# A change to a kernel

A Trainium2 kernel in raw Bass. Each change is traced through the code before it is run; then its result is given, and at the end why.

## The kernel

This version passes the check below. Parts that the changes do not touch are left out, as marked.

~~~python
from contextlib import ExitStack
import concourse.bass as bass
from concourse import mybir
ALU = mybir.AluOpType
ACT = mybir.ActivationFunctionType
F32 = mybir.dt.float32
BF16 = mybir.dt.bfloat16
I32 = mybir.dt.int32
U8 = mybir.dt.uint8
AX = mybir.AxisListType.X
SLOTS = 20
RING = 5
QG = 4
SG = 8
# ... lines 15 to 20 left out
LN_EPS = 1e-5
CLAMP = 1000000.0
AVG_D_LOG = 4.86
NEG_BIG = 1000000000.0
# ... lines 25 to 39 left out
    for layer in reversed(layers):
        rows = [(a, b, a in live, b in live) for a, b in layer if a in live or b in live]
        for a, b, _, _ in rows:
# ... lines 43 to 46 left out
    def __init__(self, eng, sem, per=0, turn=0):
        self.eng, self.sem, self.per, self.turn, self.k = eng, sem, per, turn, 0
# ... lines 49 to 52 left out
    def wait(self, back=0):
        if self.k > back:
            self.eng.wait_ge(self.sem, self.turn * self.per + self.k - back)
    def end(self):
        assert self.per == self.k, (self.per, self.k)
class Turns:
    def __init__(self, sem, per=1):
        self.sem, self.per = sem, per
    def begin(self, eng):
        eng.sem_inc(self.sem, 2 * self.per)
    def wait(self, eng, turn, k=None, behind=0):
        k = self.per if k is None else k
        eng.wait_ge(self.sem, (turn + (2 - behind)) * self.per + k if behind < 2 else turn * self.per + k)
def starts_free(eng, *sems):
    for s in sems:
        eng.sem_inc(s, 1)
def build(nc, x, adj, nodemask, W, out, stop=99):
    B, N, C = x.shape
    assert N == 128 and C == 64 and B % SG == 0
    HID = W["L0_gnn_W1"].shape[1]
    QUADS, SORTS = B // QG, B // SG
    with ExitStack() as ctx:
        def sb(name, shape, dt=F32):
            return ctx.enter_context(nc.sbuf_tensor(name, shape, dt))
        layer_sems = []
        def sem(name):
            layer_sems.append(nc.alloc_semaphore(name=name))
            return layer_sems[-1]
# ... lines 81 to 84 left out
        X = sb("X", [N, B, C])
        H = sb("H", [N, B, C])
        AT = sb("AT", [N, B, N], BF16)
        POS = sb("POS", [N, B, N], BF16)
        PARTS = sb("PARTS", [N, 3, B, C], BF16)
        identf = sb("identf", [N, N])
# ... lines 91 to 96 left out
        mask = sb("mask", [N, B])
# ... lines 98 to 105 left out
        def take(shape, dt=F32):
            size = 1
            for s in shape[1:]:
                size *= s
            words = size if dt == F32 or dt == I32 else size // 2
            a = used[0]
            used[0] += words
            assert used[0] <= ROOM, used[0]
            piece = room[0:shape[0], a:a + words]
            if dt != F32:
                piece = piece.bitcast(dt)
            names = "abcd"[:len(shape) - 1]
            if len(names) > 1:
                piece = piece.rearrange("p (" + " ".join(names) + ") -> p " + " ".join(names),
                                        **{n: s for n, s in zip(names, shape[1:])})
            return piece
        def stage_constants():
            used[0] = 0
            loaded, made, turned = sem("loaded"), sem("made"), sem("turned")
            mrow8, mrow = take([N, N // 4]), take([N, N])
            mrow8 = mrow8.bitcast(U8)
            with nc.psum_tensor("mT", [N, B], F32) as mT, nc.Block() as block:
# ... lines 128 to 274 left out
        centred, squared, var_ready, root_ready, mean_ready, h_ready, norm_step = [
            ctx.enter_context(nc.semaphore(n)) for n in ("centred", "squared", "var", "root", "mean", "h", "norm_step")]
        def stage_norm(n, parts):
            used[0] = 0
            CH = B // 4
# ... lines 280 to 741 left out
            def turns(name, per=1):
                return Turns(sem("pr_" + name), per)
# ... lines 744 to 804 left out
                    def two_quads(q, ahead):
                        add_logs(q, 0)
                        add_logs(q + 1, 1)
                        if ahead:
                            build(q + 2, 0)
                        artanh_over_z(q, 0)
                        artanh_over_z(q + 1, 1)
                        if ahead:
                            build(q + 3, 1)
                        weigh(q, 0)
                        weigh(q + 1, 1)
# ... lines 816 to 820 left out
                    def form(q, u):
                        built.wait(pe, q)
                        for k, t in enumerate(left[u]):
                            if k < 2:
                                copied.wait(pe, q, 4, behind=1)
                            else:
                                copied.wait(pe, q, k - 1)
                            for g in range(QG):
                                mm = nc.tensor.transpose(tp[k % 2][0:R, g, :], t[:, g, 0:R], identf[:])
                            mm.then_inc(turned.sem, 1)
                        copied.wait(pe, q)
                        clamped.wait(pe, q, behind=1)
                        lg.wait(pe, q, 1, behind=2)
                        for k, (o, K) in enumerate(((den, C + 2), (d2, C + 2), (gg[u], C + 3))):
                            for g in range(QG):
                                mm = nc.tensor.matmul(o[:, g, :], turnT[u][k + 1][0:K, g, :], turnT[u][0][0:K, g, :],
                                                      start=True, stop=True)
                            mm.then_inc(formed.sem, 1)
# ... lines 839 to 859 left out
                    def two_quads(q, ahead):
                        for u in range(2):
                            if ahead:
                                form(q + 2 + u, u)
                            turn_weights(q + u, u)
                            sum_neighbours(q + u, u)
# ... lines 866 to 907 left out
                    def two_quads(q, ahead):
                        for part in (logs, roots, artanh_logs):
                            part(q, 0)
                            part(q + 1, 1)
                        for u in range(2):
                            sigmoid(q + u, u)
                            if ahead:
                                copy_columns(q + 2 + u, u)
                            store(q + u, u)
# ... lines 917 to 945 left out
                    def two_quads(q, ahead):
                        for part in (bound, logits):
                            part(q, 0)
                            part(q + 1, 1)
                        for u in range(2):
                            if ahead:
                                clamp(q + 2 + u, u)
                            mask_weights(q + u, u)
# ... lines 954 to 956 left out
        def stage_expmap():
            step_v, pooled, acted = sem("ex_step"), sem("ex_pool"), sem("ex_act")
            cols = [take([N, B]) for _ in range(20)]
            dot, wa, c1, un2, xu, nn, la, th, kk, y2, xy, a1, dn, ca, cb, rn, nr, ff, i1, i2 = cols
            a, u, t, p = [take([N, B, C]) for _ in range(4)]
            S = SUMS[:, :, 0:C]
            bc = [N, B, C]
# ... lines 964 to 1037 left out
        def stage_degrees():
            summed, copied, col, logged = sem("dg_summed"), sem("dg_copied"), sem("dg_col"), sem("dg_logged")
            one, t = take([N, 1]), take([N, B])
            with nc.psum_tensor("dg", [N, B], F32) as dg, nc.Block() as block:
# ... lines 1042 to 1068 left out
        def load_pna():
            loaded = sem("pna_loaded")
            with nc.Block() as block:
                @block.sync
                def _(sp):
# ... lines 1074 to 1082 left out
                    sp.dma_start(bias[:, 2 * C:3 * C], W["L2_gnn_b_post"].partition_broadcast(N)).then_inc(loaded, 16)
                    sp.wait_ge(loaded, 160)
# ... lines 1085 to 1087 left out
        def stage_neighbour_terms():
            staged, turned, turn_copied, formed, q_ready, hi, r1, mid, r2, lo = [sem("nt_" + n) for n in (
                "staged", "turned", "turn_copied", "formed", "q_ready", "hi", "r1", "mid", "r2", "lo")]
            h4, hT, Q, ra, rb = take([N, QG, C]), take([N, 2, N]), take([N, QG, C]), take([N, QG, C]), take([N, QG, C])
            pt = [take([N, QG, C], BF16) for _ in range(2)]
            with ExitStack() as ps:
                tp = ps.enter_context(nc.psum_tensor("nt_tp", [N, 2, N], F32))
# ... lines 1095 to 1097 left out
                def _(pool):
                    with pool.Fori(0, QUADS) as q:
                        quad = bass.ds(q * QG, QG)
                        pool.wait_ge(turned, q + 1)
                        nc.gpsimd.tensor_copy(h4, H[:, quad, :]).then_inc(staged, 1)
                        pool.wait_ge(hi, q + 1)
                        nc.gpsimd.tensor_tensor(ra, Q, pt[0], ALU.subtract).then_inc(r1, 1)
                        pool.wait_ge(mid, q + 1)
                        nc.gpsimd.tensor_tensor(rb, ra, pt[1], ALU.subtract).then_inc(r2, 1)
                @block.tensor
                def _(pe):
                    starts_free(pe, turned)
                    with pe.Fori(0, QUADS) as q:
                        pe.wait_ge(staged, q + 1)
                        pe.wait_ge(turn_copied, q + 1)
# ... lines 1113 to 1115 left out
                        mm.then_inc(turned, 1)
                        pe.wait_ge(turn_copied, q + 2)
                        pe.wait_ge(q_ready, q + 1)
                        for g in range(QG):
                            side = slice((g % 2) * C, (g % 2) * C + C)
                            mm = nc.tensor.matmul(qp[:, g % 2, (g // 2) * C:(g // 2 + 1) * C], hT[side, g // 2, :],
                                                  wcat[side, C:2 * C], start=True, stop=True)
                            mm.then_inc(formed, 1)
                @block.scalar
                def _(act):
                    starts_free(act, turn_copied, q_ready)
                    with act.Fori(0, QUADS) as q:
                        quad = bass.ds(q * QG, QG)
                        act.wait_ge(turned, q + 2)
                        nc.scalar.copy(hT, tp[:]).then_inc(turn_copied, 1)
                        act.wait_ge(formed, q * 4 + 4)
                        act.wait_ge(lo, q + 1)
                        nc.scalar.copy(Q.rearrange("p (a b) c -> p b a c", b=2),
                                       qp[:, :, 0:2 * C].rearrange("p b (a c) -> p b a c", a=2)).then_inc(q_ready, 1)
                        act.wait_ge(q_ready, q + 2)
                        nc.scalar.copy(pt[0], Q).then_inc(hi, 1)
                        act.wait_ge(r1, q + 1)
                        nc.scalar.copy(pt[1], ra).then_inc(mid, 1)
                        act.wait_ge(r2, q + 1)
                        nc.scalar.copy(PARTS[:, 2, quad, :], rb)
                @block.vector
                def _(dve):
                    starts_free(dve, lo)
                    with dve.Fori(0, QUADS) as q:
                        quad = bass.ds(q * QG, QG)
                        dve.wait_ge(hi, q + 1)
                        nc.vector.tensor_copy(PARTS[:, 0, quad, :], pt[0])
                        dve.wait_ge(mid, q + 1)
                        nc.vector.tensor_copy(PARTS[:, 1, quad, :], pt[1]).then_inc(lo, 1)
        def stage_extremes():
# ... lines 1151 to 1158 left out
            with ExitStack() as ps:
                gat = [ps.enter_context(nc.psum_tensor(f"x_gat{b}", [N, SG, C], F32)) for b in range(RING)]
                block = ps.enter_context(nc.Block())
# ... lines 1162 to 1168 left out
                def _(pe):
                    def flip(s, r):
                        k = r % RING
                        pe.wait_ge(maxed, s * SLOTS + r + 1)
                        nc.tensor.matmul(gat[k][:], twice, pad[:, r, bass.ds(s * SG, SG)].unsqueeze(2).broadcast_to([N, SG, C]),
# ... lines 1174 to 1183 left out
                def _(dve):
                    starts_free(dve, minned)
                    with dve.Fori(0, SORTS) as s:
                        top, low = MAXQ[:, bass.ds(s * SG, SG), :], MINQ[:, bass.ds(s * SG, SG), :]
                        ahead = RING - 1
                        for r in range(ahead):
                            hot_slot(dve, s, r, hot, hot_ready, slot_ready)
                        for r in range(SLOTS + 3):
                            if r + ahead < SLOTS:
                                hot_slot(dve, s, r + ahead, hot, hot_ready, slot_ready)
# ... lines 1194 to 1197 left out
                                    nc.vector.tensor_copy(top, gat[k][:]).then_inc(maxed, 1)
                                else:
                                    dve.wait_ge(maxed, s * SLOTS + r)
                                    nc.vector.tensor_tensor(top, top, gat[k][:], ALU.max).then_inc(maxed, 1)
                            if r >= 3:
                                m = r - 3
                                k = m % RING
                                dve.wait_ge(flipped[k], s * TURN + m // RING + 1)
                                if m == 0:
                                    nc.vector.tensor_copy(low, gat[k][:]).then_inc(minned, 1)
                                else:
# ... lines 1209 to 1219 stand in the diff
                tp = ps.enter_context(nc.psum_tensor("pn_tp", [N, 2, 256], F32))
                pq = ps.enter_context(nc.psum_tensor("pn_pq", [N, 2, 512], F32))
                ag = ps.enter_context(nc.psum_tensor("pn_ag", [N, QG, N], F32))
                mt = ps.enter_context(nc.psum_tensor("pn_mt", [N, QG, 2, N], F32))
                jo = ps.enter_context(nc.psum_tensor("pn_jo", [N, 2, 512], F32))
                block = ps.enter_context(nc.Block())
                jv = jo[:, :, 0:6 * C].rearrange("p b (a s c) -> p b a s c", a=2, s=3)
# ... lines 1227 to 1367 stand in the diff
                        sp.dma_start(w0[side:side + C, :], W["L3_gnn_W0"]).then_inc(loaded, 16)
                    for k in range(2):
                        sp.dma_start(wh[:, k, :], W[f"L3_gnn_W{k + 1}"]).then_inc(loaded, 16)
                    sp.dma_start(wo, W["L3_gnn_Wout"]).then_inc(loaded, 16)
                    for k in range(3):
                        sp.dma_start(bb[:, k, :], W[f"L3_gnn_b{k}"].partition_broadcast(N)).then_inc(loaded, 16)
# ... lines 1374 to 1450 stand in the diff
            degree, rdeg, share, amp, att = [take([N, B]) for _ in range(5)]
            wcat, wm, bias = take([N, 3 * C]), take([N, 2, 3, C]), take([N, 3 * C])
            MAXQ, MINQ = take([N, B, C]), take([N, B, C])
            base = used[0]
            for stage in (load_pna, stage_degrees, stage_neighbour_terms, stage_extremes,
                          lambda: stage_general("xg_", False), stage_pna):
                used[0] = base
                stage()
        degree = rdeg = share = amp = att = wcat = wm = bias = MAXQ = MINQ = None
        def stage_attention():
            nonlocal x2, uw, ox, coef, cu, ncu, cox, hcox, selfl, SUMS
            used[0] = 0
            x2, uw, ox, coef, cu, ncu, cox, hcox, selfl = [take([N, B]) for _ in range(9)]
            SUMS = take([N, B, C + 2])
            base = used[0]
            for stage in (stage_columns, stage_pairs, stage_expmap):
                used[0] = base
                stage()
        x2 = uw = ox = coef = cu = ncu = cox = hcox = selfl = SUMS = None
        def stage_store():
            stored = sem("stored")
            with nc.Block() as block:
                @block.sync
                def _(sp):
                    sp.dma_start(out.rearrange("g i c -> i g c"), X[:]).then_inc(stored, 16)
# ... lines 1476 to 1513 left out
~~~

## The check

Each version is built for the chip and then run in the instruction-level simulator with its race detector on. The run must end, and the outputs must be finite and agree with the reference within bounds. A version can fail by a data race, a semaphore race, a deadlock, NaN or inf, wrong values, a read of memory that it has not written, or a refusal by the build. The simulator fills memory that was never written with NaN and refuses most reads of bytes that still belong to an earlier tile.

## Change 1, to the kernel above

~~~diff
--- before.py
+++ after.py
@@ -1209,11 +1209,19 @@
                                     dve.wait_ge(minned, s * SLOTS + m + 1)
                                     nc.vector.tensor_tensor(low, low, gat[k][:], ALU.min).then_inc(minned, 1)
         def stage_pna():
-            sg = {n: sem("pn_" + n) for n in ("staged", "turned", "turn_copied", "formed", "biased", "squared", "atf",
-                                             "agged", "msq", "pools", "root", "dv", "m_turned", "m_copied", "joined", "added")}
-            h4, hT, PQO = take([N, QG, C]), take([N, 2, N]), take([N, QG, 3 * C])
-            QQ, ATf, M4, MT = take([N, QG, C]), take([N, QG, N]), take([N, QG, 4 * C]), take([N, QG, 2, N])
-            m2, q2, pm, sq, vv, mx, mn, o1, o2, o3, o4 = [take([N, QG, C]) for _ in range(11)]
+            def turns(name, per=1):
+                return Turns(sem("pn_" + name), per)
+            staged, turned, copied, formed, biased = turns("staged"), turns("turned"), turns("copied"), turns("formed", QG), turns("biased")
+            squared, widened, summed, scaled, msq = turns("squared"), turns("widened"), turns("summed"), turns("scaled", 2), turns("msq")
+            parts, varied, floored, filled, rooted = turns("parts", 3), turns("varied"), turns("floored"), turns("filled", 4), turns("rooted")
+            m_turned, m_copied, joined, added = turns("m_turned"), turns("m_copied", 2), turns("joined"), turns("added", 5)
+            ready = sem("pn_ready")
+            h4, QQ, m2, q2, pm, sq, vv, mx, mn, o1, o2, o3, o4 = [[take([N, QG, C]) for _ in range(2)] for _ in range(13)]
+            hT = [take([N, 2, N]) for _ in range(2)]
+            PQO = [take([N, QG, 3 * C]) for _ in range(2)]
+            ATf = [take([N, QG, N]) for _ in range(2)]
+            M4 = [take([N, QG, 4 * C]) for _ in range(2)]
+            MT = [take([N, QG, 2, N]) for _ in range(2)]
             eps = take([N, 1])
             bc = [N, QG, C]
             with ExitStack() as ps:
@@ -1227,141 +1235,227 @@
                 @block.gpsimd
                 def _(pool):
                     P = nc.gpsimd
-                    starts_free(pool, sg["pools"])
-                    with pool.Fori(0, QUADS) as q:
+                    def stage(q, u):
+                        turned.wait(pool, q, behind=2)
+                        P.tensor_copy(h4[u], H[:, bass.ds(q * QG, QG), :]).then_inc(staged.sem, 1)
+                    def own_terms(q, u):
                         quad = bass.ds(q * QG, QG)
-                        pool.wait_ge(sg["turned"], q + 1)
-                        P.tensor_copy(h4, H[:, quad, :]).then_inc(sg["staged"], 1)
-                        pool.wait_ge(sg["biased"], q + 1)
-                        pool.wait_ge(sg["dv"], q * 8 + 1)
-                        P.tensor_tensor(pm, PQO[:, :, 0:C], share[:, quad].unsqueeze(2).broadcast_to(bc), ALU.mult).then_inc(sg["pools"], 1)
-                        P.tensor_tensor(mx, PQO[:, :, 0:C], MAXQ[:, quad, :], ALU.add).then_inc(sg["pools"], 1)
-                        P.tensor_tensor(mn, PQO[:, :, 0:C], MINQ[:, quad, :], ALU.add).then_inc(sg["pools"], 1)
-                        pool.wait_ge(sg["msq"], q + 1)
-                        P.tensor_tensor(vv, q2, sq, ALU.subtract).then_inc(sg["pools"], 1)
+                        biased.wait(pool, q)
+                        filled.wait(pool, q, behind=2)
+                        P.tensor_tensor(pm[u], PQO[u][:, :, 0:C], share[:, quad].unsqueeze(2).broadcast_to(bc), ALU.mult).then_inc(parts.sem, 1)
+                        P.tensor_tensor(mx[u], PQO[u][:, :, 0:C], MAXQ[:, quad, :], ALU.add).then_inc(parts.sem, 1)
+                        P.tensor_tensor(mn[u], PQO[u][:, :, 0:C], MINQ[:, quad, :], ALU.add).then_inc(parts.sem, 1)
+                    def variance(q, u):
+                        msq.wait(pool, q)
+                        rooted.wait(pool, q, behind=2)
+                        P.tensor_tensor(vv[u], q2[u], sq[u], ALU.subtract).then_inc(varied.sem, 1)
+                    staged.begin(pool)
+                    parts.begin(pool)
+                    varied.begin(pool)
+                    stage(0, 0)
+                    stage(1, 1)
+                    def two_quads(q, ahead):
+                        for u in range(2):
+                            if ahead:
+                                stage(q + 2 + u, u)
+                        own_terms(q, 0)
+                        own_terms(q + 1, 1)
+                        variance(q, 0)
+                        variance(q + 1, 1)
+                    with pool.Fori(0, QUADS // 2 - 1) as i:
+                        two_quads(i * 2, True)
+                    two_quads(QUADS - 2, False)
                 @block.tensor
                 def _(pe):
-                    starts_free(pe, sg["turned"], sg["agged"], sg["m_turned"], sg["joined"])
-                    with pe.Fori(0, QUADS) as q:
-                        pe.wait_ge(sg["staged"], q + 1)
-                        pe.wait_ge(sg["turn_copied"], q + 1)
+                    def turn(q, u):
+                        staged.wait(pe, q)
+                        copied.wait(pe, q, behind=1)
                         for pair in range(2):
-                            mm = nc.tensor.transpose(tp[:, pair, 0:N], h4[:, 2 * pair:2 * pair + 2, :].rearrange("p g c -> p (g c)"),
+                            mm = nc.tensor.transpose(tp[:, pair, 0:N], h4[u][:, 2 * pair:2 * pair + 2, :].rearrange("p g c -> p (g c)"),
                                                      identf[:])
-                        mm.then_inc(sg["turned"], 1)
-                        pe.wait_ge(sg["turn_copied"], q + 2)
+                        mm.then_inc(turned.sem, 1)
+                    def form(q, u):
+                        copied.wait(pe, q)
+                        biased.wait(pe, q, behind=1)
                         for g in range(QG):
                             side = slice((g % 2) * C, (g % 2) * C + C)
-                            mm = nc.tensor.matmul(pq[:, g % 2, (g // 2) * 3 * C:(g // 2 + 1) * 3 * C], hT[side, g // 2, :],
+                            mm = nc.tensor.matmul(pq[:, g % 2, (g // 2) * 3 * C:(g // 2 + 1) * 3 * C], hT[u][side, g // 2, :],
                                                   wcat[side, :], start=True, stop=True)
-                            mm.then_inc(sg["formed"], 1)
-                        pe.wait_ge(sg["squared"], q + 2)
-                        pe.wait_ge(sg["atf"], q + 2)
-                        pe.wait_ge(sg["biased"], q + 1)
+                            mm.then_inc(formed.sem, 1)
+                    def aggregate(q, u):
+                        squared.wait(pe, q)
+                        widened.wait(pe, q)
+                        scaled.wait(pe, q, behind=1)
                         for g in range(QG):
-                            nc.tensor.matmul(ag[:, g, 0:C], ATf[:, g, :], PQO[:, g, C:2 * C], start=True, stop=True)
-                            mm = nc.tensor.matmul(ag[:, g, C:2 * C], ATf[:, g, :], QQ[:, g, :], start=True, stop=True)
-                        mm.then_inc(sg["agged"], 1)
-                        pe.wait_ge(sg["dv"], q * 8 + 7)
-                        pe.wait_ge(sg["root"], q + 1)
-                        pe.wait_ge(sg["m_copied"], q * 2 + 1)
+                            nc.tensor.matmul(ag[:, g, 0:C], ATf[u][:, g, :], PQO[u][:, g, C:2 * C], start=True, stop=True)
+                            mm = nc.tensor.matmul(ag[:, g, C:2 * C], ATf[u][:, g, :], QQ[u][:, g, :], start=True, stop=True)
+                        mm.then_inc(summed.sem, 1)
+                    def turn_aggregates(q, u):
+                        filled.wait(pe, q)
+                        rooted.wait(pe, q)
+                        m_copied.wait(pe, q, behind=1)
                         for g in range(QG):
                             for k in range(2):
-                                mm = nc.tensor.transpose(mt[:, g, k, :], M4[:, g, k * N:(k + 1) * N], identf[:])
-                        mm.then_inc(sg["m_turned"], 1)
-                        pe.wait_ge(sg["m_copied"], q * 2 + 3)
+                                mm = nc.tensor.transpose(mt[:, g, k, :], M4[u][:, g, k * N:(k + 1) * N], identf[:])
+                        mm.then_inc(m_turned.sem, 1)
+                    def join(q, u):
+                        m_copied.wait(pe, q)
+                        added.wait(pe, q, 3, behind=1)
                         for g in range(QG):
                             for k in range(2):
-                                mm = nc.tensor.matmul(jo[:, g // 2, (g % 2) * 3 * C:(g % 2 + 1) * 3 * C], MT[:, g, k, :],
+                                mm = nc.tensor.matmul(jo[:, g // 2, (g % 2) * 3 * C:(g % 2 + 1) * 3 * C], MT[u][:, g, k, :],
                                                       wm[:, k].rearrange("p s c -> p (s c)"), start=(k == 0), stop=(k == 1))
-                        mm.then_inc(sg["joined"], 1)
+                        mm.then_inc(joined.sem, 1)
+                    for t in (turned, formed, summed, m_turned, joined):
+                        t.begin(pe)
+                    for u in range(2):
+                        turn(u, u)
+                        form(u, u)
+                    def two_quads(q, ahead):
+                        for u in range(2):
+                            aggregate(q + u, u)
+                            if ahead:
+                                turn(q + 2 + u, u)
+                        for u in range(2):
+                            turn_aggregates(q + u, u)
+                            if ahead:
+                                form(q + 2 + u, u)
+                        for u in range(2):
+                            join(q + u, u)
+                    with pe.Fori(0, QUADS // 2 - 1) as i:
+                        two_quads(i * 2, True)
+                    two_quads(QUADS - 2, False)
                 @block.scalar
                 def _(act):
                     S = nc.scalar
-                    starts_free(act, sg["turn_copied"], sg["m_copied"], sg["squared"], sg["atf"])
-                    act.wait_ge(sg["dv"], 1)
-                    nc.scalar.preload_act_table(ACT.Sqrt)
-                    with act.Fori(0, QUADS) as q:
-                        quad = bass.ds(q * QG, QG)
-                        act.wait_ge(sg["turned"], q + 2)
-                        S.copy(hT, tp[:, :, 0:N]).then_inc(sg["turn_copied"], 1)
-                        act.wait_ge(sg["agged"], q + 1)
-                        S.copy(ATf, AT[:, quad, :]).then_inc(sg["atf"], 1)
-                        act.wait_ge(sg["biased"], q + 1)
-                        S.activation(QQ, PQO[:, :, C:2 * C], ACT.Square).then_inc(sg["squared"], 1)
-                        act.wait_ge(sg["dv"], q * 8 + 3)
-                        act.wait_ge(sg["pools"], q * 4 + 1)
-                        S.activation(sq, m2, ACT.Square).then_inc(sg["msq"], 1)
-                        act.wait_ge(sg["dv"], q * 8 + 8)
-                        act.wait_ge(sg["m_turned"], q + 1)
-                        S.activation(M4[:, :, 3 * C:4 * C], vv, ACT.Sqrt, bias=eps).then_inc(sg["root"], 1)
-                        act.wait_ge(sg["m_turned"], q + 2)
-                        act.wait_ge(sg["joined"], q + 1)
+                    def copy_in(q, u):
+                        turned.wait(act, q)
+                        formed.wait(act, q, behind=2)
+                        S.copy(hT[u], tp[:, :, 0:N]).then_inc(copied.sem, 1)
+                    def widen(q, u):
+                        summed.wait(act, q, behind=2)
+                        S.copy(ATf[u], AT[:, bass.ds(q * QG, QG), :]).then_inc(widened.sem, 1)
+                        biased.wait(act, q)
+                        S.activation(QQ[u], PQO[u][:, :, C:2 * C], ACT.Square).then_inc(squared.sem, 1)
+                    def square_mean(q, u):
+                        scaled.wait(act, q)
+                        varied.wait(act, q, behind=2)
+                        S.activation(sq[u], m2[u], ACT.Square).then_inc(msq.sem, 1)
+                    def root(q, u):
+                        floored.wait(act, q)
+                        m_turned.wait(act, q, behind=2)
+                        S.activation(M4[u][:, :, 3 * C:4 * C], vv[u], ACT.Sqrt, bias=eps).then_inc(rooted.sem, 1)
+                    def copy_aggregates(q, u):
+                        m_turned.wait(act, q)
+                        joined.wait(act, q, behind=2)
                         for half in range(2):
-                            S.copy(MT[:, 2 * half:2 * half + 2], mt[:, 2 * half:2 * half + 2]).then_inc(sg["m_copied"], 1)
+                            S.copy(MT[u][:, 2 * half:2 * half + 2], mt[:, 2 * half:2 * half + 2]).then_inc(m_copied.sem, 1)
+                    for t in (copied, widened, squared, msq, rooted, m_copied):
+                        t.begin(act)
+                    act.wait_ge(ready, 1)
+                    S.preload_act_table(ACT.Sqrt)
+                    for u in range(2):
+                        copy_in(u, u)
+                        widen(u, u)
+                    def two_quads(q, ahead):
+                        for u in range(2):
+                            square_mean(q + u, u)
+                            if ahead:
+                                copy_in(q + 2 + u, u)
+                        for u in range(2):
+                            root(q + u, u)
+                            copy_aggregates(q + u, u)
+                            if ahead:
+                                widen(q + 2 + u, u)
+                    with act.Fori(0, QUADS // 2 - 1) as i:
+                        two_quads(i * 2, True)
+                    two_quads(QUADS - 2, False)
                 @block.vector
                 def _(dve):
                     V = nc.vector
-                    dv = sg["dv"]
-                    def wait_dv(q, k):
-                        dve.wait_ge(dv, q * 8 + k + 1)
-                    V.memset(eps, LN_EPS).then_inc(dv, 1)
-                    starts_free(dve, sg["added"])
-                    with dve.Fori(0, QUADS) as q:
+                    def add_bias(q, u):
+                        formed.wait(dve, q)
+                        filled.wait(dve, q, behind=2)
+                        summed.wait(dve, q, behind=2)
+                        V.tensor_tensor(PQO[u].rearrange("p (a b) c -> p b a c", b=2),
+                                        pq[:, :, 0:6 * C].rearrange("p b (a c) -> p b a c", a=2),
+                                        bias.unsqueeze(1).unsqueeze(1).broadcast_to([N, 2, 2, 3 * C]), ALU.add).then_inc(biased.sem, 1)
+                    def scale(q, u):
+                        rb = rdeg[:, bass.ds(q * QG, QG)].unsqueeze(2).broadcast_to(bc)
+                        summed.wait(dve, q)
+                        varied.wait(dve, q, behind=2)
+                        V.tensor_tensor(m2[u], ag[:, :, 0:C], rb, ALU.mult).then_inc(scaled.sem, 1)
+                        V.tensor_tensor(q2[u], ag[:, :, C:2 * C], rb, ALU.mult).then_inc(scaled.sem, 1)
+                    def fill(q, u):
                         quad = bass.ds(q * QG, QG)
-                        dve.wait_ge(sg["formed"], q * 4 + 4)
-                        wait_dv(q, 0)
-                        V.tensor_tensor(PQO.rearrange("p (a b) c -> p b a c", b=2),
-                                        pq[:, :, 0:6 * C].rearrange("p b (a c) -> p b a c", a=2),
-                                        bias.unsqueeze(1).unsqueeze(1).broadcast_to([N, 2, 2, 3 * C]), ALU.add).then_inc(sg["biased"], 1)
-                        dve.wait_ge(sg["agged"], q + 2)
-                        rb = rdeg[:, quad].unsqueeze(2).broadcast_to(bc)
-                        V.tensor_tensor(m2, ag[:, :, 0:C], rb, ALU.mult).then_inc(dv, 1)
-                        V.tensor_tensor(q2, ag[:, :, C:2 * C], rb, ALU.mult).then_inc(dv, 1)
-                        dve.wait_ge(sg["pools"], q * 4 + 4)
-                        wait_dv(q, 2)
-                        dve.wait_ge(sg["m_turned"], q + 1)
-                        V.tensor_tensor(M4[:, :, 0:C], m2, pm, ALU.add).then_inc(dv, 1)
-                        V.tensor_scalar(M4[:, :, C:2 * C], mx, -NEG_BIG, None, ALU.max).then_inc(dv, 1)
-                        V.tensor_scalar(M4[:, :, 2 * C:3 * C], mn, NEG_BIG, None, ALU.min).then_inc(dv, 1)
-                        V.tensor_tensor(o3, PQO[:, :, 2 * C:3 * C], X[:, quad, :], ALU.add).then_inc(dv, 1)
-                        dve.wait_ge(sg["pools"], q * 4 + 5)
-                        V.tensor_scalar(vv, vv, 0.0, None, ALU.max).then_inc(dv, 1)
-                        dve.wait_ge(sg["joined"], q + 2)
-                        o1v, o2v = [o.rearrange("p (b a) c -> p b a c", b=2) for o in (o1, o2)]
-                        ampb = amp[:, quad].rearrange("p (b a) -> p b a", b=2).unsqueeze(3).broadcast_to([N, 2, 2, C])
-                        attb = att[:, quad].rearrange("p (b a) -> p b a", b=2).unsqueeze(3).broadcast_to([N, 2, 2, C])
-                        added = sg["added"]
-                        dve.wait_ge(added, q * 4 + 1)
-                        V.tensor_tensor(o1v, jv[:, :, :, 1, :], ampb, ALU.mult).then_inc(added, 1)
-                        V.tensor_tensor(o2v, jv[:, :, :, 2, :], attb, ALU.mult).then_inc(added, 1)
-                        V.tensor_tensor(o4.rearrange("p (b a) c -> p b a c", b=2), jv[:, :, :, 0, :],
-                                        o3.rearrange("p (b a) c -> p b a c", b=2), ALU.add).then_inc(dv, 1)
-                        dve.wait_ge(added, q * 4 + 3)
-                        V.tensor_tensor(o1, o1, o2, ALU.add).then_inc(added, 1)
-                        dve.wait_ge(added, q * 4 + 4)
-                        wait_dv(q, 8)
-                        V.tensor_tensor(X[:, quad, :], o1, o4, ALU.add).then_inc(added, 1)
+                        parts.wait(dve, q)
+                        scaled.wait(dve, q)
+                        m_turned.wait(dve, q, behind=2)
+                        V.tensor_tensor(M4[u][:, :, 0:C], m2[u], pm[u], ALU.add).then_inc(filled.sem, 1)
+                        V.tensor_scalar(M4[u][:, :, C:2 * C], mx[u], -NEG_BIG, None, ALU.max).then_inc(filled.sem, 1)
+                        V.tensor_scalar(M4[u][:, :, 2 * C:3 * C], mn[u], NEG_BIG, None, ALU.min).then_inc(filled.sem, 1)
+                        added.wait(dve, q, behind=2)
+                        V.tensor_tensor(o3[u], PQO[u][:, :, 2 * C:3 * C], X[:, quad, :], ALU.add).then_inc(filled.sem, 1)
+                        varied.wait(dve, q)
+                        V.tensor_scalar(vv[u], vv[u], 0.0, None, ALU.max).then_inc(floored.sem, 1)
+                    def finish(q, u):
+                        quad = bass.ds(q * QG, QG)
+                        joined.wait(dve, q)
+                        added.wait(dve, q, behind=1)
+                        o1v, o2v, o3v, o4v = [o[u].rearrange("p (b a) c -> p b a c", b=2) for o in (o1, o2, o3, o4)]
+                        ampb, attb = [t[:, quad].rearrange("p (b a) -> p b a", b=2).unsqueeze(3).broadcast_to([N, 2, 2, C])
+                                      for t in (amp, att)]
+                        V.tensor_tensor(o1v, jv[:, :, :, 1, :], ampb, ALU.mult).then_inc(added.sem, 1)
+                        V.tensor_tensor(o2v, jv[:, :, :, 2, :], attb, ALU.mult).then_inc(added.sem, 1)
+                        V.tensor_tensor(o4v, jv[:, :, :, 0, :], o3v, ALU.add).then_inc(added.sem, 1)
+                        added.wait(dve, q, 2)
+                        V.tensor_tensor(o1[u], o1[u], o2[u], ALU.add).then_inc(added.sem, 1)
+                        added.wait(dve, q, 4)
+                        V.tensor_tensor(X[:, quad, :], o1[u], o4[u], ALU.add).then_inc(added.sem, 1)
+                    V.memset(eps, LN_EPS).then_inc(ready, 1)
+                    for t in (biased, scaled, filled, floored, added):
+                        t.begin(dve)
+                    add_bias(0, 0)
+                    add_bias(1, 1)
+                    def two_quads(q, ahead):
+                        for u in range(2):
+                            scale(q + u, u)
+                        for u in range(2):
+                            fill(q + u, u)
+                        for u in range(2):
+                            if ahead:
+                                add_bias(q + 2 + u, u)
+                        for u in range(2):
+                            finish(q + u, u)
+                    with dve.Fori(0, QUADS // 2 - 1) as i:
+                        two_quads(i * 2, True)
+                    two_quads(QUADS - 2, False)
         def stage_gcn():
             HID = W["L3_gnn_W1"].shape[0]
-            loaded = sem("gc_loaded")
-            staged, turned, turn_copied, atf = [sem("gc_" + n) for n in ("staged", "turned", "turn_copied", "atf")]
-            msg_done, msg_ready, agg_done, act_ready, out_done, added = [sem("gc_" + n) for n in (
-                "msg_done", "msg_ready", "agg_done", "act_ready", "out_done", "added")]
-            h4, hT, ATf = take([N, QG, C]), take([N, 2, N]), take([N, QG, N])
-            msg, hid = take([N, QG, HID]), take([N, QG, N])
-            y1, y2 = take([N, QG, C]), take([N, QG, C])
+            LAYERS = 3
+            loaded, even_done = sem("gc_loaded"), sem("gc_even_done")
+            def turns(name, per=1):
+                return Turns(sem("gc_" + name), per)
+            staged, turned, copied = turns("staged"), turns("turned"), turns("copied", 2)
+            messaged, biased, summed, rectified = [[turns(f"{n}{u}_", LAYERS) for u in range(2)]
+                                                   for n in ("messaged", "biased", "summed", "rectified")]
+            joined, added = turns("joined"), turns("added", 3)
+            h4 = [take([N, QG, C]) for _ in range(2)]
+            hT = [take([N, 2, N]) for _ in range(2)]
+            ATf = [take([N, QG, N]) for _ in range(2)]
+            msg = [take([N, QG, HID]) for _ in range(2)]
+            hid = [take([N, QG, N]) for _ in range(2)]
+            y1 = [take([N, QG, C]) for _ in range(2)]
+            y2 = [take([N, QG, C]) for _ in range(2)]
             w0, wh = take([N, HID]), take([N, 2, HID])
             wo, bb, bo = take([N, C]), take([N, 3, HID]), take([N, C])
-            bcm = [N, QG, HID]
             with ExitStack() as ps:
                 tp = ps.enter_context(nc.psum_tensor("gc_tp", [N, 2, 256], F32))
                 m0 = ps.enter_context(nc.psum_tensor("gc_m0", [N, 2, 512], F32))
-                mp = ps.enter_context(nc.psum_tensor("gc_mp", [N, QG, HID], F32))
-                ap = ps.enter_context(nc.psum_tensor("gc_ap", [N, QG, N], F32))
-                op = ps.enter_context(nc.psum_tensor("gc_op", [N, 2, 256], F32))
+                mp = [ps.enter_context(nc.psum_tensor(f"gc_mp{u}", [N, QG, HID], F32)) for u in range(2)]
+                ap = [ps.enter_context(nc.psum_tensor(f"gc_ap{u}", [N, QG, N], F32)) for u in range(2)]
+                op = ps.enter_context(nc.psum_tensor("gc_op", [N, 2 * QG, C], F32))
                 block = ps.enter_context(nc.Block())
-                opv = op[:].rearrange("p a (g c) -> p (a g) c", c=C)[:, 0:QG, :]
                 @block.sync
                 def _(sp):
                     for side in (0, C):
@@ -1374,77 +1468,150 @@
                     sp.dma_start(bo, W["L3_gnn_bout"].partition_broadcast(N)).then_inc(loaded, 16)
                 @block.gpsimd
                 def _(pool):
-                    with pool.Fori(0, QUADS) as q:
-                        pool.wait_ge(turned, q + 1)
-                        nc.gpsimd.tensor_copy(h4, H[:, bass.ds(q * QG, QG), :]).then_inc(staged, 1)
+                    staged.begin(pool)
+                    with pool.Fori(0, QUADS // 2) as i:
+                        for u in range(2):
+                            q = i * 2 + u
+                            turned.wait(pool, q, behind=2)
+                            nc.gpsimd.tensor_copy(h4[u], H[:, bass.ds(q * QG, QG), :]).then_inc(staged.sem, 1)
                 @block.tensor
                 def _(pe):
-                    starts_free(pe, turned, agg_done, out_done)
-                    pe.wait_ge(loaded, 144)
-                    with pe.Fori(0, QUADS) as q:
-                        pe.wait_ge(staged, q + 1)
-                        pe.wait_ge(turn_copied, q + 1)
+                    def turn(i, u):
+                        q = i * 2 + u
+                        staged.wait(pe, q)
+                        copied.wait(pe, q, behind=1)
                         for pair in range(2):
-                            mm = nc.tensor.transpose(tp[:, pair, 0:N], h4[:, 2 * pair:2 * pair + 2, :].rearrange("p g c -> p (g c)"),
+                            mm = nc.tensor.transpose(tp[:, pair, 0:N], h4[u][:, 2 * pair:2 * pair + 2, :].rearrange("p g c -> p (g c)"),
                                                      identf[:])
-                        mm.then_inc(turned, 1)
-                        pe.wait_ge(turn_copied, q + 2)
+                        mm.then_inc(turned.sem, 1)
+                    def first_message(i, u):
+                        q = i * 2 + u
+                        copied.wait(pe, q)
+                        biased[1 - u].wait(pe, i, 1, behind=1 - u)
                         for g in range(QG):
                             side = slice((g % 2) * C, (g % 2) * C + C)
-                            mm = nc.tensor.matmul(m0[:, g % 2, (g // 2) * HID:(g // 2 + 1) * HID], hT[side, g // 2, :],
+                            mm = nc.tensor.matmul(m0[:, g % 2, (g // 2) * HID:(g // 2 + 1) * HID], hT[u][side, g // 2, :],
                                                   w0[side, :], start=True, stop=True)
-                            mm.then_inc(msg_done, 1)
-                        pe.wait_ge(atf, q + 1)
-                        for layer in range(3):
-                            if layer:
-                                for g in range(QG):
-                                    mm = nc.tensor.matmul(mp[:, g, :], hid[:, g, :], wh[:, layer - 1, :], start=True, stop=True)
-                                mm.then_inc(msg_done, 1)
-                            pe.wait_ge(msg_ready, q * 3 + layer + 1)
-                            for g in range(QG):
-                                mm = nc.tensor.matmul(ap[:, g, :], msg[:, g, :], ATf[:, g, :], start=True, stop=True)
-                            mm.then_inc(agg_done, 1)
-                            pe.wait_ge(act_ready, q * 3 + layer + 1)
-                        pe.wait_ge(added, q * 3 + 1)
+                            if g == QG - 2:
+                                mm.then_inc(even_done, 1)
+                        mm.then_inc(messaged[u].sem, 1)
+                    def message(i, u, layer):
+                        q = i * 2 + u
+                        rectified[u].wait(pe, i, layer)
+                        if layer == 1:
+                            biased[u].wait(pe, i, behind=1)
+                        else:
+                            biased[u].wait(pe, i, layer)
                         for g in range(QG):
-                            mm = nc.tensor.matmul(opv[:, g, :], hid[:, g, :], wo, start=True, stop=True)
-                        mm.then_inc(out_done, 1)
+                            mm = nc.tensor.matmul(mp[u][:, g, :], hid[u][:, g, :], wh[:, layer - 1, :], start=True, stop=True)
+                        mm.then_inc(messaged[u].sem, 1)
+                    def aggregate(i, u, layer):
+                        q = i * 2 + u
+                        biased[u].wait(pe, i, layer + 1)
+                        if layer == 0:
+                            rectified[u].wait(pe, i, behind=1)
+                        else:
+                            rectified[u].wait(pe, i, layer)
+                        for g in range(QG):
+                            mm = nc.tensor.matmul(ap[u][:, g, :], msg[u][:, g, :], ATf[u][:, g, :], start=True, stop=True)
+                        mm.then_inc(summed[u].sem, 1)
+                    def join(i, u):
+                        q = i * 2 + u
+                        rectified[u].wait(pe, i)
+                        added.wait(pe, q, 1, behind=1)
+                        for g in range(QG):
+                            mm = nc.tensor.matmul(op[:, g, :], hid[u][:, g, :], wo, start=True, stop=True)
+                        mm.then_inc(joined.sem, 1)
+                    for t in [turned, joined] + messaged + summed:
+                        t.begin(pe)
+                    pe.sem_inc(even_done, 1)
+                    pe.wait_ge(loaded, 144)
+                    turn(0, 0)
+                    turn(0, 1)
+                    def two_quads(i, ahead):
+                        first_message(i, 0)
+                        first_message(i, 1)
+                        if ahead:
+                            turn(i + 1, 0)
+                        aggregate(i, 0, 0)
+                        aggregate(i, 1, 0)
+                        if ahead:
+                            turn(i + 1, 1)
+                        for layer in range(1, LAYERS):
+                            message(i, 0, layer)
+                            message(i, 1, layer)
+                            aggregate(i, 0, layer)
+                            aggregate(i, 1, layer)
+                        join(i, 0)
+                        join(i, 1)
+                    with pe.Fori(0, QUADS // 2 - 1) as i:
+                        two_quads(i, True)
+                    two_quads(QUADS // 2 - 1, False)
                 @block.scalar
                 def _(act):
-                    starts_free(act, turn_copied)
-                    with act.Fori(0, QUADS) as q:
-                        act.wait_ge(turned, q + 2)
-                        nc.scalar.copy(hT, tp[:, :, 0:N]).then_inc(turn_copied, 1)
-                        nc.scalar.copy(ATf, AT[:, bass.ds(q * QG, QG), :]).then_inc(atf, 1)
-                        for layer in range(3):
-                            act.wait_ge(agg_done, q * 3 + layer + 2)
-                            if layer == 0:
-                                act.wait_ge(out_done, q + 1)
-                            nc.scalar.activation(hid, ap[:], ACT.Relu).then_inc(act_ready, 1)
+                    def copy_in(i, u):
+                        q = i * 2 + u
+                        turned.wait(act, q)
+                        messaged[u].wait(act, i, 1, behind=1)
+                        nc.scalar.copy(hT[u], tp[:, :, 0:N]).then_inc(copied.sem, 1)
+                        summed[u].wait(act, i, behind=1)
+                        nc.scalar.copy(ATf[u], AT[:, bass.ds(q * QG, QG), :]).then_inc(copied.sem, 1)
+                    def rectify(i, u, layer):
+                        q = i * 2 + u
+                        summed[u].wait(act, i, layer + 1)
+                        if layer == 0:
+                            joined.wait(act, q, behind=2)
+                        nc.scalar.activation(hid[u], ap[u][:], ACT.Relu).then_inc(rectified[u].sem, 1)
+                    for t in [copied] + rectified:
+                        t.begin(act)
+                    copy_in(0, 0)
+                    copy_in(0, 1)
+                    def two_quads(i, ahead):
+                        for layer in range(LAYERS):
+                            rectify(i, 0, layer)
+                            rectify(i, 1, layer)
+                        if ahead:
+                            copy_in(i + 1, 0)
+                            copy_in(i + 1, 1)
+                    with act.Fori(0, QUADS // 2 - 1) as i:
+                        two_quads(i, True)
+                    two_quads(QUADS // 2 - 1, False)
                 @block.vector
                 def _(dve):
                     V = nc.vector
-                    starts_free(dve, added)
+                    def add_bias(i, u, layer):
+                        q = i * 2 + u
+                        messaged[u].wait(dve, i, layer + 1)
+                        if layer == 0:
+                            dve.wait_ge(even_done, q + 2)
+                            summed[u].wait(dve, i, behind=1)
+                            V.tensor_tensor(msg[u].rearrange("p (a b) c -> p b a c", b=2),
+                                            m0[:, :, 0:2 * HID].rearrange("p b (a c) -> p b a c", a=2),
+                                            bb[:, 0, :].unsqueeze(1).unsqueeze(1).broadcast_to([N, 2, 2, HID]),
+                                            ALU.add).then_inc(biased[u].sem, 1)
+                        else:
+                            summed[u].wait(dve, i, layer)
+                            V.tensor_tensor(msg[u], mp[u][:], bb[:, layer, :].unsqueeze(1).broadcast_to([N, QG, HID]),
+                                            ALU.add).then_inc(biased[u].sem, 1)
+                    def finish(i, u):
+                        q = i * 2 + u
+                        quad = bass.ds(q * QG, QG)
+                        joined.wait(dve, q)
+                        added.wait(dve, q, behind=1)
+                        V.tensor_tensor(y1[u], op[:, 0:QG, :], bo.unsqueeze(1).broadcast_to([N, QG, C]), ALU.add).then_inc(added.sem, 1)
+                        added.wait(dve, q, 1)
+                        V.tensor_tensor(y2[u], y1[u], mask[:, quad].unsqueeze(2).broadcast_to([N, QG, C]), ALU.mult).then_inc(added.sem, 1)
+                        added.wait(dve, q, 2)
+                        V.tensor_tensor(X[:, quad, :], X[:, quad, :], y2[u], ALU.add).then_inc(added.sem, 1)
+                    for t in [added] + biased:
+                        t.begin(dve)
                     dve.wait_ge(loaded, 144)
-                    with dve.Fori(0, QUADS) as q:
-                        quad = bass.ds(q * QG, QG)
-                        for layer in range(3):
-                            dve.wait_ge(msg_done, q * 6 + 4 + layer)
-                            dve.wait_ge(agg_done, q * 3 + layer + 1)
-                            if layer == 0:
-                                V.tensor_tensor(msg.rearrange("p (a b) c -> p b a c", b=2),
-                                                m0[:, :, 0:2 * HID].rearrange("p b (a c) -> p b a c", a=2),
-                                                bb[:, 0, :].unsqueeze(1).unsqueeze(1).broadcast_to([N, 2, 2, HID]),
-                                                ALU.add).then_inc(msg_ready, 1)
-                            else:
-                                V.tensor_tensor(msg, mp[:], bb[:, layer, :].unsqueeze(1).broadcast_to(bcm), ALU.add).then_inc(msg_ready, 1)
-                        dve.wait_ge(out_done, q + 2)
-                        dve.wait_ge(added, q * 3 + 1)
-                        V.tensor_tensor(y1, opv, bo.unsqueeze(1).broadcast_to([N, QG, C]), ALU.add).then_inc(added, 1)
-                        dve.wait_ge(added, q * 3 + 2)
-                        V.tensor_tensor(y2, y1, mask[:, quad].unsqueeze(2).broadcast_to([N, QG, C]), ALU.mult).then_inc(added, 1)
-                        dve.wait_ge(added, q * 3 + 3)
-                        V.tensor_tensor(X[:, quad, :], X[:, quad, :], y2, ALU.add).then_inc(added, 1)
+                    with dve.Fori(0, QUADS // 2) as i:
+                        for layer in range(LAYERS):
+                            add_bias(i, 0, layer)
+                            add_bias(i, 1, layer)
+                        finish(i, 0)
+                        finish(i, 1)
         def stage_aggregation():
             nonlocal degree, rdeg, share, amp, att, wcat, wm, bias, MAXQ, MINQ
             used[0] = 0
~~~

### Trace

**Step 1. Hunks in order.**
- Hunk 1 (`stage_pna` head): the semaphores become `Turns`, `ready` replaces the first `dv` count, and every SBUF scratch tile is doubled by `u`.
- Hunk 2, `stage_pna` engines: Pool, PE, ACT and DVE are rewritten as two-quad bodies with a prologue and an `ahead` flag. PSUM `tp, pq, ag, mt, jo` stay single.
- Hunk 2, `stage_gcn` head: scratch is doubled, `mp` and `ap` become two tensors each, `op` becomes `[N, 2 * QG, C]`, and `even_done` is new. `messaged, biased, summed, rectified` exist per `u`, with 3 counts each; `copied` has 2 counts.
- Hunk 3 (`stage_gcn` engines): Pool, PE, ACT and DVE are rewritten. PE looks ahead with `turn(i + 1, u)`, ACT with `copy_in(i + 1, u)`.

**Step 2. What the helper counts.** `begin` adds `2 * self.per`. `wait` asks for `(turn + (2 - behind)) * self.per + k` when `behind < 2`, else `turn * self.per + k`. With per 1, `behind=0` on turn 0 asks 3 against a start of 2, so the first real increment is needed. `behind=1` asks 2 and `behind=2` asks 1, both met at the start. With per 2, `begin` gives 4, and a full wait one behind on turn q asks (q+1)*2+2.

**Step 3. Space.** PSUM in `stage_gcn`: `tp` 1 bank, `m0` 2, `op` 8*64*4 = 2048 bytes, 1 bank; `mp` and `ap` are two tensors each, one bank apiece at HID 128, so 8 in all. `stage_pna` holds 1+2+1+2+2 = 8 and did so before. `ROOM`, B and HID are not printed, so the SBUF total for the doubled scratch cannot be formed.

**Step 4. PNA prologue.** Does it move? Pool stages 0 and 1. PE `turn(0)` takes `staged` 3, and ACT `copy_in(0)` takes `turned` 3. PE `form(0)` then gives four `formed` counts (8 to 12), and DVE `add_bias(0, 0)` asks 2*4+4 = 12. `turn(1)` needs `copied` of quad 0, already given; `form(1)` needs `biased` of quad 0, given by DVE. ACT `widen(0)` waits on the same bias and then copies quad 1. The prologue runs through.

**Step 5. PNA middle trip, at q.**
- PE `aggregate(q)`, `turn(q+2)`, `aggregate(q+1)`, `turn(q+3)`. The last needs `copied` of q+2.
- ACT gives that second in its body, after `square_mean(q)`, which needs `scaled` of q. DVE `scale(q)` needs `summed` of q, already issued on PE. This closes.
- `turn_aggregates(q)` needs `filled` and `rooted` of q. DVE `fill(q)` needs `parts` and `varied`; Pool supplies them after `msq` of q.
- ACT `widen(q+2)` sits before `root(q+1)` and needs `biased` of q+2. DVE reaches `add_bias(q+2)` after both fills, and PE has `form(q+2)` before `turn_aggregates(q+1)`. No cycle is found.

**Step 6. PNA reuse two quads later.** Is any slot rewritten too early? `PQO[u]` is rewritten after `filled` (Pool's reads lie behind `parts`, and the o3 read is count 4) and `summed` (the Square lies behind it). `m2[u]` waits on `varied` of q-2, which lies behind `msq`; its own fill read was covered by the `filled.wait(dve, q, behind=2)` in `add_bias`. `vv[u]` waits on `rooted`, `M4[u]` on `m_turned`, `MT[u]` on `joined`, `o3[u]` on `added`. `o4` is written as count 3 and read after `added.wait(dve, q, 4)`. `eps` is written before `ready`, which ACT waits on. All are ordered.

**Step 7. GCN first message.** `m0` bank 0 is written by g = 0, 2 from partitions 0-63, and bank 1 by g = 1, 3 from partitions 64-127. `messaged` rides on g = 3 and `even_done` on g = 2; DVE takes both: `dve.wait_ge(even_done, q + 2)`, starting at 1 with one count per quad. Reuse of `m0` for u = 1 waits on `biased[0]` at (i+2)*3+1; for u = 0 on `biased[1]` of the previous trip. Both are sound.

**Step 8. GCN lookahead on PE.** Can `turn(i + 1, 1)` be satisfied where it stands? PE order in `two_quads(i, True)`: first messages, `turn(i + 1, 0)`, `aggregate(i, 0, 0)`, `aggregate(i, 1, 0)`, `turn(i + 1, 1)`, then layers 1 and 2.

Take i = 0. `turn(1, 0)` has q = 2 and `copied.wait(pe, q, behind=1)` asks 3*2+2 = 8. ACT's prologue copied quads 0 and 1: 4+2+2 = 8. It passes, and PE writes `tp` for quad 2.

`turn(1, 1)` has q = 3 and asks 4*2+2 = 10. The two missing counts come from `copy_in(1, 0)`, quad 2.

**Step 9. When ACT gives them.** ACT's body runs the whole loop `for layer in range(LAYERS)` with both `rectify` calls, and only then `if ahead: copy_in(i + 1, 0)`. `rectify(0, 0, 0)` asks `summed[0]` 2*3+1 = 7, and gets it from the layer 0 aggregate (6+1). `rectify(0, 1, 0)` likewise.

`rectify(0, 0, 1)` asks `summed[0]` 8. That count comes from `aggregate(0, 0, 1)`, which stands on PE after `turn(1, 1)`. PE waits for `copied` 10 and ACT waits for `summed[0]` 8, each behind the other in an in-order stream.

**Step 10. Is there another source?** `copied.sem` is incremented only by the two copies in `copy_in` and by `begin`. `summed[0].sem` is incremented only by `aggregate` and `begin`. DVE, in `add_bias(0, 0, 1)`, asks `messaged[0]` 8, also from PE past the blocked point. Pool adds nothing. PE's pull-ahead of weight loads does not move a matmul past another, per the Trainium skill's TensorE page. The cycle stands.

**Step 11. Does the looping body run?** The range of `pe.Fori(0, QUADS // 2 - 1)` is empty only for B = 8. B is not printed, but the two-quad loops and B-wide batching point to more than 8. For any larger B, trip 0 hangs.

**Step 12. Remaining GCN places.** `hid[u]` is rewritten at layer 0 behind `joined` two quads back. `op` reuse waits on count 1 of `added` for the previous quad. `hT[u]` reuse lies behind the bias chain and so behind `even_done`. No race is seen there.

**Step 13. Weighing.** The PNA stage appears sound. The GCN stage has a certain cycle on every schedule: PE at `turn(1, 1)` needing `copied` 10 with 8 present, ACT at `rectify(0, 0, 1)` needing `summed[0]` 8 with 7 present. An SBUF refusal is only a possibility that cannot be totalled. The forecast is a deadlock.

Verdict before the run: it deadlocks (chance of passing: 4 in 100).

### Result

The version deadlocked.

~~~text
DeadlockException: Deadlock detected!
simulate(): machine quiescent with 11 timeline(s) still parked — deadlock:
  Core 0: PE waits for ACT, ACT waits for PE.
  The program has branches, so an instruction said to be still to come may never run.
  Core 0: PE is stuck at I-7921 (Matmult, kernel.py:1484): gc_copied (Sem174) is 8 and must be >= 10. ACT I-8141 (TensorCopy, kernel.py:1556) would add 1, but comes 7 instructions after I-8124, where ACT is stuck; 3 more instructions would add to it.
  Core 0: ACT is stuck at I-8124 (Activation, kernel.py:1564): gc_summed0_ (Sem179) is 7 and must be >= 8. PE I-7904 (Matmult, kernel.py:1516) adds 1 on each pass of its loop, and PE is stuck in that loop at I-7921; 5 more instructions would add to it.
  Core 0: PL is stuck at I-8698 (FusedRegOps, just before kernel.py:1476): gc_turned (Sem173) is 5 and must be >= 6. PE I-7896 (Matmult, kernel.py:1484) adds 1 on each pass of its loop, and PE is stuck in that loop at I-7921; 1 more instruction would add to it.
  Core 0: SP is stuck at I-8312 (EventSemaphore, just before kernel.py:1642): barrier_Pool
~~~

## Trying a fix

Steps 8 to 10: PE at `turn(1, 1)` has `gc_copied` 8 against 10, ACT at `rectify(0, 0, 1)` has `gc_summed0_` 7 against 8. The ATf copy needs all three aggregates, so `turn(i + 1, 1)` must follow them on PE; moving ACT's whole `copy_in` up would still cycle.

~~~diff
--- before.py
+++ after.py
@@ -1536,6 +1536,4 @@
                         aggregate(i, 0, 0)
                         aggregate(i, 1, 0)
-                        if ahead:
-                            turn(i + 1, 1)
                         for layer in range(1, LAYERS):
                             message(i, 0, layer)
@@ -1545,4 +1543,6 @@
                         join(i, 0)
                         join(i, 1)
+                        if ahead:
+                            turn(i + 1, 1)
                     with pe.Fori(0, QUADS // 2 - 1) as i:
                         two_quads(i, True)
~~~

PE now issues layers 1 and 2 and both joins first, so ACT finishes its rectify calls and reaches `copy_in(1, 0)`, whose two counts make `copied` 10. `turn(1, 1)` then feeds `copy_in(1, 1)`. Both turns still precede the next first messages, and no tile, count or wait changes. ACT's order stays, so the `hT` reuse remains behind the bias chain. The remaining risk is a race or wrong value that the deadlock hid in later trips. Chance of passing: 89 in 100.

The patched version passed the check.

The run confirms that the moved call ends the cycle and shows no race or wrong value behind it; the patched version was not run on a chip. The patch cures the fault. It gives up the overlap of `turn(i + 1, 1)` with layers 1 and 2; `turn(i + 1, 0)` stays ahead. "must follow them on PE" is too strong: the `hT` copy could be split off, moved up and given its own semaphore.

## Why change 1 failed

The rule: a wait inside an in-order stream can be met only if its supplier does not itself stand behind work that follows the wait. It comes from the code's waits and the message. Before the change, ACT made both copies ahead of its layer loop and PE turned no later quad inside its own.

A chip would be harmed too: these are real semaphore waits, and the Trainium skill's page on debugging hangs lists an unsatisfiable set of waits as a cause.

The trace in hindsight. The forecast was right. Steps 8 and 9 decided it and hold, and the message repeats their figures; step 10 holds too and closed the search for another source. Two other steps each hold a false sentence that does not touch the verdict: step 1 says that every scratch tile is doubled, but `eps` stays single, and step 5 puts `parts` after `msq`, though Pool's `own_terms` gives `parts` before `variance` waits on `msq`. Step 11 inferred from unprinted B that the looped body runs; the message settles it by placing PE "in that loop". Step 3 left the SBUF total open and took HID 128 as a condition; the build reached the simulator, which settles the space. The patched version leaves `stage_pna` as the change wrote it and moves one lookahead call in `stage_gcn`, so its pass bears out steps 4 and 5 on progress and supports steps 6, 7 and 12 in the simulator.

To carry over. When work for the next trip is moved ahead inside one engine's loop, compute the count its wait needs and find the supplier's place in the other engine's program order; if an earlier wait there depends on work behind the moved instruction, the two engines lock.
